# A change to a kernel

A Trainium2 kernel in raw Bass. Each change is traced through the code before it is run; then its result is given, and at the end why.

## The inputs

From the reference program:

~~~python
kernel_name = 'mk_vit_tower_d2_tok_img256_r4_6ba091'
~~~

The reference program's inputs, by name, type and shape:

~~~text
x: float32 [64, 3, 224, 224]
L0_tok_W: float32 [64, 768]
L0_tok_b: float32 [64]
L0_attn_Wq: float32 [512, 64]
L0_attn_Wk: float32 [64, 64]
L0_attn_Wv: float32 [64, 64]
L0_attn_Wo: float32 [64, 512]
L0_ffn_Wg: float32 [8, 64]
L0_ffn_bg: float32 [8]
L0_ffn_W1: float32 [8, 256, 64]
L0_ffn_b1: float32 [8, 256]
L0_ffn_W2: float32 [8, 64, 256]
L0_ffn_b2: float32 [8, 64]
L1_attn_ln1_g: float32 [64]
L1_attn_ln1_b: float32 [64]
L1_attn_Wx: float32 [64, 256]
L1_attn_bx: float32 [256]
L1_attn_Wq: float32 [32, 4]
L1_attn_Wk: float32 [32, 4]
L1_attn_Wv: float32 [32, 32]
L1_attn_Wo: float32 [256, 64]
L1_attn_bo: float32 [64]
L1_attn_ln2_g: float32 [64]
L1_attn_ln2_b: float32 [64]
L1_attn_W1: float32 [64, 256]
L1_attn_b1: float32 [256]
L1_attn_W2: float32 [256, 64]
L1_attn_b2: float32 [64]
L1_ffn_attention_mask: float32 [8, 1, 1, 1024]
L1_ffn_wr: float32 [64, 1]
L1_ffn_br: float32 [1]
L1_ffn_w1: float32 [64, 256]
L1_ffn_b1: float32 [256]
L1_ffn_w2: float32 [256, 64]
L1_ffn_b2: float32 [64]
~~~

## The kernel

This version passes the check below. Parts that the changes do not touch are left out, as marked.

~~~python
from contextlib import ExitStack
import numpy as np
import concourse.bass as bass
from concourse import mybir
F32 = mybir.dt.float32
F32R = mybir.dt.float32r
ALU = mybir.AluOpType
ACT = mybir.ActivationFunctionType
AX_X = mybir.AxisListType.X
C = 64
PATCH = 16
SIDE = 14
TOK = SIDE * SIDE
CH = TOK // 2
G = 4
PAIR = 2 * TOK
IMG_ROW = 64
HALF_PX = PATCH // 2
QUADS = 8
HEADS = 8
EXPERTS = 8
EP = EXPERTS // 2
HCH = 2 * EXPERTS
# ... lines 24 to 29 stand in the diff
DEPTH1 = 4
WO_AFTER = 2
DEPTH = 5
def at_least(eng, sem, value):
    if isinstance(value, int) and value <= 0:
        return
    eng.wait_ge(sem, value)
def wait_apart(eng, waits, sem, value):
    at_least(eng, sem, value)
    if not isinstance(value, int):
        eng.sem_inc(waits, 1)
class Links:
    def __init__(self, eng, sem, j, n):
        self.eng, self.sem, self.base, self.n, self.k = eng, sem, j * n, n, 0
    def mark(self, ins):
        self.k += 1
        ins.then_inc(self.sem, 1)
    def wait(self):
        self.eng.wait_ge(self.sem, self.base + self.k)
    def link(self, ins):
        self.mark(ins)
        self.wait()
# ... lines 52 to 56 left out
def vit_tower(nc, a, out):
    B = a["x"].shape[0]
    NP = B // 2
    with ExitStack() as ctx:
        def sb(name, shape, dt=F32):
            return ctx.enter_context(nc.sbuf_tensor(name, shape, dt))
        def sem(name):
            return ctx.enter_context(nc.semaphore(name))
        bank = [ctx.enter_context(nc.psum_tensor(f"bank{i}", [128, 512], F32)) for i in range(8)]
        v_dram = nc.dram_tensor("v_scratch", (NP, 2, C, TOK), F32, kind="Internal").ap()
        ctx_dram = nc.dram_tensor("ctx_scratch", (NP, 2, TOK, HEADS * C), F32, kind="Internal").ap()
        ident = sb("ident", [128, 128])
        ident2 = sb("ident2", [128, C])
        pick = sb("pick", [C, EP, 2, C])
        pick_r = sb("pick_r", [C, EP, 2 * C], F32R)
        tie_tok = sb("tie_tok", [CH, 2, TOK])
        tie_exp = sb("tie_exp", [CH, EXPERTS, EXPERTS])
        eps = sb("eps", [CH, G])
        half = sb("half", [CH, G])
# ... lines 76 to 79 left out
        wg_hi, wg_lo = sb("wg_hi", [128, EXPERTS], F32R), sb("wg_lo", [128, EXPERTS], F32R)
# ... lines 81 to 105 left out
        bg_b = sb("bg_b", [CH, EXPERTS])
# ... lines 107 to 109 left out
        wv_n, wg_n = sb("wv_n", [C, 2 * C]), sb("wg_n", [EXPERTS, 2 * C])
# ... lines 111 to 117 left out
        h_t = sb("h_t", [128, TOK])
# ... lines 119 to 125 left out
        v_lin = sb("v_lin", [128, TOK])
# ... lines 127 to 131 left out
        psum_ = [sb(f"psums{c}", [CH, HEADS]) for c in range(2)]
        rsum = [sb(f"rsum{c}", [CH, HEADS]) for c in range(2)]
        prob = [sb(f"prob{c}", [128, HEADS * TOK]) for c in range(2)]
        prob_t = [sb(f"prob_t{c}", [128, 2 * HEADS * CH]) for c in range(2)]
        ctx_sb = [sb(f"ctx_sb{c}", [CH, HEADS * C]) for c in range(2)]
        ctx_r = [sb(f"ctx_r{m}", [128, 4, TOK]) for m in range(2)]
        hid = sb("hid", [128, 2, 4, PAIR])
        x_px = hid[:, :, :, :].rearrange("p a b t -> p (a b t)").rearrange("p (m q t) -> p m q t", m=2, q=HALF_PX)
        w1_n = hid[:, :, :, :].rearrange("p a b t -> p (a b t)")[:, 0:HCH * 2 * C].rearrange("p (q c) -> p q c", q=HCH)
        w2_n = prob_t[1][:, 0:EP * 256].rearrange("p (q n) -> p q n", q=EP)
        wtok_n = prob[0][0:C, 0:3 * PATCH * PATCH]
        wq_n = prob[1][0:C, 0:2 * HEADS * C].rearrange("p (n c) -> p n c", n=HEADS)
# ... lines 144 to 150 stand in the diff
        gsum = sb("gsum", [CH, G])
        comb = sb("comb", [CH, G, EXPERTS])
        comb2 = sb("comb2", [CH, G, C])
        comb_t = sb("comb_t", [C, PAIR], F32R)
        comb_b = prob[0][:, :].rearrange("p (q t) -> p q t", q=EP)
        prod = prob[1][:, :].rearrange("p (q t) -> p q t", q=EP)
        x_m, x_l1, x_l2, x_l3 = (x_parts[:, k * PAIR:(k + 1) * PAIR] for k in range(4))
        turned = prob_t[0][0:CH, 0:3 * G * 2 * C].rearrange("p (k g d c) -> p k g d c", k=3, g=G, d=2)
        y_m, y_2, x4 = (turned[:, k] for k in range(3))
        tie_w = prob_t[1][0:CH, 0:G * TOK].rearrange("p (g t) -> p g t", g=G)
        w_b = prob_t[1][0:CH, G * TOK:G * TOK + PAIR]
        base3 = prob_t[1][0:CH, G * TOK + PAIR:G * TOK + PAIR + G * C].rearrange("p (g c) -> p g c", g=G)
        fx, h4, o_t, o_sb = (ctx_sb[k // 2][:, :].rearrange("p (k g c) -> p k g c", k=2, g=G)[:, k % 2] for k in range(4))
        hid2, hid3 = (ctx_r[m][:, :, :].rearrange("p (k m) t -> p k (m t)", k=2) for m in range(2))
        x3 = sb("x3", [CH, G, C])
        x3b = sb("x3b", [CH, G, C])
# ... lines 167 to 173 stand in the diff
        q_t = sb("q_t", [C, 2, CH])
        kx = sb("kx", [C + 1, 2, 32])
        m_t = sb("m_t", [C, 2, LH, LR])
        m_bd = sb("m_bd", [C, 2, C])
        base2 = sb("base2", [CH, G, C])
        w_i = sb("w_i", [CH, G])
        rank_w = sb("rank_w", [CH, G])
        w_sel = sb("w_sel", [CH, G])
        S = {}
        def sems(names):
            for n in names.split():
                S[n] = sem(n)
        sems("w_first w_loaded consts_ready zeroed setup_mm setup_done setup_link")
        for n in NORMS:
            sems(f"ln_{n} pow_{n}")
        sems("x_ld0 x_ld1 x_spread tok_ready tok_stored h0_ready h0_stored xt_ready xt_stored v_ready v_stored "
# ... lines 190 to 196 stand in the diff
        sems("l2_xt l2_hi l2_split l2_ff l2_gelu l2_out l2_h4 l2_base")
        sems("l3_xt l3_hi l3_split l3_w l3_wb l3_wi l3_wis l3_rank l3_ff l3_gelu l3_out l3_t l3_mul l3_fin l3_base "
             "l3_stored")
        v_ld = (S["v_ld0"], S["v_ld1"])
        x_ld = (S["x_ld0"], S["x_ld1"])
        ctx_wr, ctx_ld = (S["ctx_wr0"], S["ctx_wr1"]), (S["ctx_ld0"], S["ctx_ld1"])
        GATE_LINKS, KLINKS, QLINKS = 12, 3, 6
        SETUP = ["tok0", "tok1", "a0", "a1", "wv", "wo", "wg", "w1_0", "w1_1", "w1_2", "w1_3", "w2_0", "w2_1",
                 "wx", "bfull", "wqk", "qb", "kb", "vt", "u0", "u1", "u2", "u3", "b1m"]
        idx = {n: k for k, n in enumerate(SETUP)}
        def sbank(name):
            return bank[idx[name] % 8]
        def g_cols(g):
            c, m = g // 2, g % 2
            return slice(m * TOK + c * CH, m * TOK + (c + 1) * CH)
# ... lines 212 to 229 left out
        def weight_loads():
# ... lines 231 to 233 left out
            for k in range(2):
                w = slice(k * C, (k + 1) * C)
# ... lines 236 to 258 left out
            for i in range(4):
                r = slice(LD * i, LD * (i + 1))
# ... lines 261 to 276 left out
        def _(sp):
# ... lines 278 to 292 left out
            def read_ctx(j, m):
# ... lines 294 to 296 left out
                src = ctx_dram[j, m].rearrange("s n -> (s n)").rearrange("(k p t) -> p k t", k=4, t=TOK)
# ... lines 298 to 307 left out
                def at(lag, step, *args):
                    if live(lag):
                        step(i - lag, *args)
# ... lines 311 to 316 left out
                at(2, read_v, 1)
                at(2, read_v, 0)
                at(3, write_ctx, 2)
                at(3, write_ctx, 3)
                at(3, read_ctx, 0)
            run_lagged(sp, NP, DEPTH1, body1)
            for j in range(0, NP):
                sp.wait_ge(S["l3_fin"], j + 1)
                for c in range(2):
                    dst = out.rearrange("(j m) (c p) d -> j c p m d", m=2, c=2)[j, c]
                    sp.dma_start(dst, o_sb[:, 2 * c:2 * c + 2, :]).then_inc(S["l3_stored"], 16)
            sp.wait_ge(S["l3_stored"], 32 * NP)
# ... lines 329 to 335 stand in the diff
            nc.gpsimd.affine_select(out=ident[:], in_=ident[:], compare_op=ALU.not_equal, fill=1.0, base=0,
                                    pattern=[[-1, 128]], channel_multiplier=1).then_inc(S["consts_ready"], 1)
            nc.gpsimd.affine_select(out=tie_tok[:], in_=tie_tok[:], compare_op=ALU.is_gt, fill=0.0, base=0,
                                    pattern=[[CH, 2], [-1, TOK]], channel_multiplier=1).then_inc(S["consts_ready"], 1)
            nc.gpsimd.affine_select(out=tie_exp[:], in_=tie_exp[:], compare_op=ALU.is_gt, fill=0.0, base=0,
                                    pattern=[[1, 8], [-1, 8]], channel_multiplier=0).then_inc(S["consts_ready"], 1)
            for k, base in ((10, 0), (12, -C)):
                pool.wait_ge(S["consts_ready"], k)
                nc.gpsimd.affine_select(out=pick[:], in_=pick[:], compare_op=ALU.not_equal, fill=1.0,
                                        base=base // 2, pattern=[[-2, EP], [-1, 2], [0, C]],
                                        channel_multiplier=1).then_inc(S["consts_ready"], 1)
                nc.gpsimd.affine_select(out=ident2[:], in_=ident2[:], compare_op=ALU.not_equal, fill=1.0, base=base,
                                        pattern=[[-1, C]], channel_multiplier=1).then_inc(S["consts_ready"], 1)
            def rstd_pow(j, n):
                pool.wait_ge(S[f"ln_{n}"], LN[n] * j + 2)
                at_least(pool, S[f"pow_{n}"], POW[n] * j)
                nc.gpsimd.tensor_tensor(ve[n][:, :], mv[n][:, :, 1], eps[:, :], ALU.add).then_inc(S[f"pow_{n}"], 1)
                pool.wait_ge(S[f"pow_{n}"], POW[n] * j + 1)
                nc.gpsimd.tensor_tensor(rstd[n][:, :], ve[n][:, :], half[:, :], ALU.pow).then_inc(S[f"pow_{n}"], 1)
            def norm_apply(j, n):
                tt = nc.gpsimd.tensor_tensor
                scale = rstd[n][:, :].unsqueeze(2).to_broadcast([CH, G, C])
# ... lines 358 to 365 left out
                tt(dst[:, :, :], h[:, j], mv[n][:, :, 0:1].to_broadcast([CH, G, C]),
                   ALU.subtract).then_inc(S[f"pow_{n}"], 1)
                pool.wait_ge(S[f"pow_{n}"], POW[n] * j + 3)
                if n == "3":
                    tt(x3[:, :, :], x3[:, :, :], scale, ALU.mult).then_inc(S["ln_3"], 1)
                else:
                    at_least(pool, S["xm_t"], j)
                    for k in range(2):
                        tt(y_m[:, :, k, :], centred[:, :, :], scale, ALU.mult).then_inc(S["ln_m"], 1)
            def finish_pair(j):
# ... lines 376 to 378 left out
                nc.gpsimd.tensor_tensor(o_sb[:, :, :], o_t[:, :, :], base3[:, :, :], ALU.add).then_inc(S["l3_fin"], 1)
            pool.wait_ge(S["consts_ready"], 14)
            def spread_x(j, k):
                m, half = k // 2, k % 2
# ... lines 383 to 389 left out
                dst = x_px[IMG_ROW * half:IMG_ROW * (half + 1), m, :, :].rearrange("p q (r c) -> p r c q", r=SIDE)
                nc.gpsimd.tensor_copy(dst, src[:, :, :, HALF_PX * half:HALF_PX * (half + 1)])\
                    .then_inc(S["x_spread"], 1)
            def pow_a(j):
                pool.wait_ge(S["x_spread"], min(4 * j + 5, 4 * NP))
                rstd_pow(j, "a")
            def body1(i, live):
                def at(lag, step, *args):
                    if live(lag):
                        step(i - lag, *args)
                at(2, spread_x, 1)
                at(2, spread_x, 2)
                at(2, spread_x, 3)
                at(1, spread_x, 0)
# ... lines 404 to 417 stand in the diff
                    pool.wait_ge(S["prod_sum"], 3 * j + ep - 1)
                nc.gpsimd.tensor_tensor(prod[:, 0, :], prod[:, 0, :], prod[:, ep, :],
                                        ALU.add).then_inc(S["prod_sum"], 1)
            def base_mlp(j):
                pool.wait_ge(S["l1_fx"], j + 1)
                at_least(pool, S["l2_h4"], j)
                nc.gpsimd.tensor_tensor(base2[:, :, :], h[:, j], fx[:, :, :], ALU.add).then_inc(S["l2_base"], 1)
                pool.wait_ge(S["l2_base"], 2 * j + 1)
                nc.gpsimd.tensor_tensor(base2[:, :, :], base2[:, :, :],
                                        mb2_b[:, :].unsqueeze(1).to_broadcast([CH, G, C]),
                                        ALU.add).then_inc(S["l2_base"], 1)
            def base_ffn(j):
                pool.wait_ge(S["ln_6"], LN["6"] * (j + 1))
                at_least(pool, S["l3_fin"], j)
                nc.gpsimd.tensor_tensor(base3[:, :, :], x4[:, :, 0, :], h4[:, :, :], ALU.add).then_inc(S["l3_base"], 1)
            def base_attn(j):
                pool.wait_ge(S["ln_3"], LN["3"] * (j + 1))
                at_least(pool, S["l1_fx"], j)
                nc.gpsimd.tensor_tensor(x3b[:, :, :], x3[:, :, :],
                                        bo_b[:, :].unsqueeze(1).to_broadcast([CH, G, C]),
# ... lines 438 to 444 stand in the diff
            def body(i, live):
                def at(lag, step, *args):
                    if live(lag):
                        step(i - lag, *args)
                at(5, base_ffn)
                at(2, rstd_pow, "3")
                at(2, norm_apply, "3")
                at(4, rstd_pow, "6")
                at(2, rstd_pow, "4")
                at(3, rstd_pow, "5")
                at(0, rstd_pow, "m")
                at(3, base_mlp)
                at(0, norm_apply, "m")
                at(1, sum_experts, 1)
                at(2, base_attn)
                at(5, route)
# ... lines 461 to 467 stand in the diff
            pe.wait_ge(S["w_first"], 16 * N_FIRST)
            pe.wait_ge(S["consts_ready"], 14)
            def begin(name, *needs):
                at_least(pe, S["setup_done"], idx[name] - 7)
                for n in needs:
                    pe.wait_ge(S["setup_done"], idx[n] + 1)
            def done(ins):
                ins.then_inc(S["setup_mm"], 1)
            def mm(o, l, r, start=True, stop=True):
                return nc.tensor.matmul(o, l, r, start=start, stop=stop)
            def flat(t):
                return t[:, :, :, :].rearrange("p g k c -> p g (k c)")
            w_view = wtok_n.rearrange("e (k q) -> e q k", q=PATCH)
            for b in range(2):
                begin(f"tok{b}")
                o = sbank(f"tok{b}")[0:48, :].rearrange("p (q e) -> p q e", e=C)
                for q in range(8):
                    last = nc.tensor.transpose(o[:, q, :], w_view[:, 8 * b + q, :], ident[0:C, 0:C])
# ... lines 486 to 492 left out
            done(nc.tensor.transpose(sbank("wv")[:, 0:C], wv_n[:, :], ident[0:C, 0:C]))
            begin("wo")
            for k in range(4):
                last = nc.tensor.transpose(sbank("wo")[:, k * C:(k + 1) * C], wo_n[:, k * 128:(k + 1) * 128],
                                           ident[0:C, 0:C])
            done(last)
            begin("wg")
            done(nc.tensor.transpose(sbank("wg")[:, 0:EXPERTS], wg_n[:, :], ident[0:EXPERTS, 0:EXPERTS]))
            for b in range(4):
                begin(f"w1_{b}")
                for k in range(4):
                    last = nc.tensor.transpose(sbank(f"w1_{b}")[:, k * 128:(k + 1) * 128],
                                               w1_n[:, 4 * b + k, :], ident[:, :])
                done(last)
            for b in range(2):
                begin(f"w2_{b}")
                for k in range(4):
                    ep, hc = 2 * b + k // 2, k % 2
                    last = nc.tensor.transpose(sbank(f"w2_{b}")[:, k * 128:(k + 1) * 128],
                                               w2_n[:, ep, hc * 128:(hc + 1) * 128], ident[:, :])
# ... lines 513 to 515 left out
            for k in range(2):
                last = nc.tensor.transpose(sbank("wx")[:, k * C:(k + 1) * C], wx_n[:, k * 128:(k + 1) * 128],
                                           ident[0:C, 0:C])
# ... lines 519 to 530 left out
            for k in range(2):
                last = mm(sbank("qb")[0:CH, 0:32], wxa[:, k, C:C + 1].to_broadcast([128, CH]), bdq[:, k, :],
# ... lines 533 to 542 left out
            for i in range(4):
                begin(f"u{i}", "vt")
                r = slice(LD * i, LD * (i + 1))
# ... lines 546 to 556 left out
            def tok_part(j, q0, q1):
# ... lines 558 to 561 left out
                for q in range(q0, q1):
                    for m in range(2):
                        last = mm(bank[0][m * C:(m + 1) * C, 0:TOK], w_tok[:, q, :], x_px[:, m, q, :],
# ... lines 565 to 567 left out
            def h0_turn(j):
                pe.wait_ge(S["tok_stored"], j + 1)
                for c in range(2):
                    last = nc.tensor.transpose(bank[0][0:CH, 256 + c * 128:256 + (c + 1) * 128],
                                               h_t[:, c * CH:(c + 1) * CH], ident[:, :])
                last.then_inc(S["h0_ready"], 1)
            def turn_norm(y, o, ln, j, ready):
                pe.wait_ge(S[ln], LN[ln[3:]] * (j + 1))
                for g in range(G):
                    last = nc.tensor.transpose(o[:, g_cols(g)], y[:, g, 0:2 * C], ident[0:CH, 0:CH])
                last.then_inc(S[ready], 1)
            def v_mm(j):
                pe.wait_ge(S["xt_stored"], j + 1)
                for m in range(2):
                    r = slice(m * C, (m + 1) * C)
                    last = mm(bank[0][r, 0:TOK], wv_t[r, :], x_a[j % 2][r, m * TOK:(m + 1) * TOK])
                last.then_inc(S["v_ready"], 1)
            def g_mm(j, k):
                pe.wait_ge(S["xt_stored"], j + 1)
                free_slot(pe, "g", j, k)
                for odd, b in enumerate(slot_banks("g", j, k)):
                    r = slice(odd * C, (odd + 1) * C)
                    mm(bank[b][:, 0:PAIR], a_w[r, k, :], x_a[j % 2][r, :]).then_inc(S["g_ready"], 1)
            def scores(j, q):
# ... lines 592 to 596 left out
                for i in range(2):
                    for odd in range(2):
                        r = slice(odd * C, (odd + 1) * C)
                        last = mm(bank[banks[odd]][0:CH, i * TOK:(i + 1) * TOK],
                                  g_sb[j % 2][r, 2 * hh + i, m * TOK + c * CH:m * TOK + (c + 1) * CH],
                                  x_a[j % 2][r, m * TOK:(m + 1) * TOK])
# ... lines 603 to 605 left out
            def turn_probs(j, u, k):
# ... lines 607 to 612 left out
                for q in range(4):
                    last = nc.tensor.transpose(bank[PT_BANK[t % 2]][0:CH, q * CH:(q + 1) * CH],
                                               p[:, 4 * hh + q, tc * CH:(tc + 1) * CH], ident[0:CH, 0:CH])
# ... lines 616 to 628 left out
            def turn_ctx(j, u):
                pe.wait_ge(S["pv_kept"], 4 * j + u + 1)
                for q in range(4):
                    last = nc.tensor.transpose(bank[7][0:CH, q * 128:(q + 1) * 128], ctx_t[:, q * CH:(q + 1) * CH],
                                               ident[:, :])
# ... lines 634 to 649 left out
                def at(lag, step, *args):
                    if live(lag):
                        step(i - lag, *args)
# ... lines 653 to 698 left out
            def gate_mm(j):
                pe.wait_ge(S["xm_split"], j + 1)
                for g in range(G):
                    o = bank[4][0:CH, PAIR + g * EXPERTS:PAIR + (g + 1) * EXPERTS]
                    mm(o, x_m[:, g_cols(g)], wg_hi[:, :], start=True, stop=False)
                    last = mm(o, x_m[:, g_cols(g)], wg_lo[:, :], start=False, stop=True)
                last.then_inc(S["gate_ready"], 1)
            def turn_gate(j):
                wait_apart(pe, S["pe_waits"], S["gate_link"], GATE_LINKS * (j + 1))
                for g in range(G):
                    last = nc.tensor.transpose(bank[4][0:C, g_cols(g)], comb2[:, g, :], ident[0:CH, 0:CH])
                last.then_inc(S["comb_ready"], 1)
            def spread_gate(j, ep):
                if ep == 0:
                    pe.wait_ge(S["comb_stored"], j + 1)
                else:
                    pe.wait_ge(S["cb_stored"], EP * j + ep)
                mm(bank[4][:, 0:PAIR], pick_r[:, ep, :], comb_t[:, :]).then_inc(S["cb_ready"], 1)
            def ff1(j, u):
                for q in (2 * u, 2 * u + 1):
                    if q == 0:
                        pe.wait_ge(S["xm_split"], j + 1)
                    at_least(pe, S["relu_done"], HCH * j + q - 1)
                    mm2(bank[q % 2][:, 0:PAIR], w1_hi[:, q, :], w1_lo[:, q, :], x_m[:, :]).then_inc(S["ff1_ready"], 1)
# ... lines 723 to 732 left out
            def moe_out(j):
                pe.wait_ge(S["prod_sum"], 3 * j + 3)
                for g in range(G):
                    last = mm(bank[2][0:CH, g * C:(g + 1) * C], prod[:, 0, g_cols(g)], ident2[:, :])
                last.then_inc(S["moe_ready"], 1)
            def l1_k(j):
                pe.wait_ge(S["l1_split"], j + 1)
                mm2(bank[5][0:32, 0:PAIR], wqk_hi[:, 32:64], wqk_lo[:, 32:64], x_l1[:, :]).then_inc(S["l1_k"], 1)
            def l1_q(j):
                pe.wait_ge(S["l1_kb"], j + 1)
                for g in range(G):
                    o = bank[5][0:CH, g * 32:(g + 1) * 32]
                    mm(o, x_l1[:, g_cols(g)], wqk_hi[:, 0:32], start=True, stop=False)
# ... lines 746 to 752 stand in the diff
                                               kl[:, m, c * CH:(c + 1) * CH], ident[0:32, 0:32])
                last.then_inc(S["l1_kt"], 1)
            def l1_g(j):
                pe.wait_ge(S["l1_kts"], j + 1)
                for m in range(2):
                    for c in range(2):
                        last = mm(bank[5][0:C + 1, 256 + m * 32:256 + (m + 1) * 32], n3[:, 2 * c + m, C:2 * C + 1],
                                  k_t[:, 2 * c + m, :], start=(c == 0), stop=(c == 1))
                last.then_inc(S["l1_g"], 1)
            def l1_qt(j):
                pe.wait_ge(S["l1_gs"], j + 1)
                wait_apart(pe, S["pe_waits"], S["l1_qlink"], QLINKS * (j + 1))
                q = ql[:, :, :].rearrange("p (c n) r -> p c (n r)", c=2)
                for c in range(2):
                    last = nc.tensor.transpose(bank[5][0:C, c * CH:(c + 1) * CH], q[:, c, :], ident[0:CH, 0:CH])
# ... lines 768 to 772 left out
            def l1_mt(j):
                wait_apart(pe, S["pe_waits"], S["l1_ms"], j + 1)
                nc.tensor.transpose(bank[5][0:C, 384:384 + C], m_t[:, :, :, :].rearrange("p m n r -> p (m n r)"),
                                    ident[0:C, 0:C]).then_inc(S["l1_mt"], 1)
            def l1_attn(j):
                pe.wait_ge(S["l1_mts"], 2 * (j + 1))
                pe.wait_ge(S["l1_qts"], j + 1)
                for c in range(2):
                    last = mm(bank[5][0:CH, c * 128:(c + 1) * 128], q_t[:, c, :],
                              m_bd[:, :, :].rearrange("p m o -> p (m o)"))
# ... lines 783 to 800 left out
            def l3_wi(j):
                wait_apart(pe, S["pe_waits"], S["l3_wb"], j + 1)
                for g in range(G):
                    last = nc.tensor.transpose(bank[7][0:CH, 400 + g:401 + g], w_b[0:1, g_cols(g)], ident[0:1, 0:1])
                last.then_inc(S["l3_wi"], 1)
            def turn_xm(j):
                at_least(pe, S["cb_stored"], EP * j)
                turn_norm(flat(y_m), bank[4], "ln_m", j, "xm_t")
# ... lines 809 to 829 left out
                def at(lag, step, *args):
                    if live(lag):
                        step(i - lag, *args)
# ... lines 833 to 873 left out
        def _(act):
# ... lines 875 to 883 left out
            def exps(j, u, k):
# ... lines 885 to 890 left out
                for i in range(2):
                    n = 4 * (k // 2) + 2 * i + k % 2
                    last = nc.scalar.activation(prob[c][0:CH, n * TOK:(n + 1) * TOK],
                                                bank[b][0:CH, i * TOK:(i + 1) * TOK], ACT.Exp,
# ... lines 895 to 910 left out
            def store_tok(j):
                act.wait_ge(S["tok_ready"], j + 1)
                at_least(act, S["h0_ready"], j)
                nc.scalar.activation(h_t[:, :], bank[0][:, 0:TOK], ACT.Identity,
# ... lines 915 to 918 left out
                def at(lag, step, *args):
                    if live(lag):
                        step(i - lag, *args)
# ... lines 922 to 952 left out
            def relu(j, q):
                ep = q // 4
                act.wait_ge(S["ff1_ready"], HCH * j + q + 1)
# ... lines 956 to 959 left out
            def store_comb(j):
                act.wait_ge(S["comb_ready"], j + 1)
                at_least(act, S["cb_ready"], EP * j)
                nc.scalar.activation(comb_t[:, :], bank[4][0:C, 0:PAIR], ACT.Copy).then_inc(S["comb_stored"], 1)
            def store_gate(j, ep):
                act.wait_ge(S["cb_ready"], EP * j + ep + 1)
                at_least(act, S["prod_done"], EP * (j - 1) + ep + 1)
                nc.scalar.activation(comb_b[:, ep, :], bank[4][:, 0:PAIR], ACT.Copy).then_inc(S["cb_stored"], 1)
            def k_bias_add(j):
                act.wait_ge(S["l1_k"], j + 1)
                at_least(act, S["l1_kt"], j)
                nc.scalar.activation(kl[:, :, :], bank[5][0:32, 0:PAIR].rearrange("p (m t) -> p m t", m=2),
                                     ACT.Identity, bias=k_bias[:, :]).then_inc(S["l1_kb"], 1)
            def k_exp(j):
                act.wait_ge(S["l1_klink"], KLINKS * j + 1)
                for m in range(2):
                    last = nc.scalar.activation(kl[:, m, :], kl[:, m, :], ACT.Exp, bias=kmax[:, m:m + 1],
                                                accum_out=ksum[:, m:m + 1])
                last.then_inc(S["l1_kexp"], 1)
            def q_exp(j):
                act.wait_ge(S["l1_qlink"], QLINKS * j + 3)
                nc.scalar.activation(ql[:, :, :], ql[:, :, :], ACT.Exp).then_inc(S["l1_qexp"], 1)
            def gate_exp(j):
                act.wait_ge(S["gate_link"], GATE_LINKS * j + 3)
# ... lines 984 to 990 stand in the diff
                act.wait_ge(S[ff], 2 * j + k + 1)
                if k == 0:
                    at_least(act, S[out_sem], j)
                nc.scalar.activation(hid_t[:, k, :], bank[b][:, 0:PAIR], func,
                                     bias=bias[:, k:k + 1]).then_inc(S[done], 1)
            def l2_gelu(j, k):
                gelu(j, k, 6, "l2_ff", "l2_gelu", hid2, m1_bias, ACT.Gelu, "l2_out")
            def l3_gelu(j, k):
                gelu(j, k, 7, "l3_ff", "l3_gelu", hid3, fb1_c, ACT.Gelu_apprx_tanh, "l3_out")
            def hi_xm(j):
                hi_part(j, x_m, 4, "xm_t", "xm_hi", "ff1_ready", HCH * j)
# ... lines 1002 to 1007 left out
            def body2(i, live):
                def at(lag, step, *args):
                    if live(lag):
                        step(i - lag, *args)
# ... lines 1012 to 1029 left out
                at(0, gate_exp)
# ... lines 1031 to 1047 left out
        def _(dve):
            V = nc.vector
            def tt(o, x, y, op):
                return V.tensor_tensor(o, x, y, op)
# ... lines 1052 to 1054 left out
            for t in (w_tok[:], bdq[:], bdk[:], bdv[:], m_bd[:]):
                zero.mark(V.memset(t, 0.0))
            zero.mark(V.memset(comb2[:], 0.0))
            zero.mark(V.memset(n3[:, :, 2 * C:2 * C + 1], 1.0))
            zero.mark(V.memset(g1_aug[C:C + 1, :], 1.0))
            zero.wait()
            dve.wait_ge(S["consts_ready"], 14)
            zero.mark(V.tensor_copy(pick_r[:, :, :], pick[:, :, :, :].rearrange("p q r d -> p q (r d)")))
# ... lines 1063 to 1067 left out
            def split(hi, lo, src, scalar):
                zero.link(V.tensor_scalar(hi, src, scalar, None, ALU.mult))
                return V.scalar_tensor_tensor(out=lo, in0=src, scalar=scalar, in1=hi.bitcast(F32), op0=ALU.mult,
                                              op1=ALU.subtract)
# ... lines 1072 to 1075 left out
            scale = float(np.float32(1.0) / np.sqrt(HEADS).astype(np.float32))
            for b in range(2):
                start(f"a{b}")
                for r in range(2):
                    p = slice(r * C, (r + 1) * C)
                    own = sbank(f"a{b}")[p, 256 * r:256 * (r + 1)].rearrange("p (n c) -> p n c", n=2)[:, :, 0:C]
                    last = V.tensor_scalar(a_w[p, b, :].rearrange("p (n c) -> p n c", n=2), own, scale, None, ALU.mult)
                    if r == 0:
                        zero.mark(last)
# ... lines 1085 to 1091 left out
            finish(split(wg_hi[:, :], wg_lo[:, :], sbank("wg")[:, 0:EXPERTS], 1.0))
            for b in range(4):
                start(f"w1_{b}")
                w = slice(4 * b, 4 * b + 4)
# ... lines 1096 to 1102 left out
            for i in range(4):
                r = slice(LD * i, LD * (i + 1))
                for k in range(2):
                    n = 4 * k + i
                    zero.mark(V.tensor_copy(bdq[r, k, n * LR:(n + 1) * LR], q1_n[r, :]))
                    zero.mark(V.tensor_copy(bdk[r, k, n * LR:(n + 1) * LR], k1_n[r, :]))
                zero.mark(V.tensor_copy(bdv[r, r], v1_n[r, :]))
            zero.wait()
            start("wx")
            wx_t = sbank("wx")[:, 0:2 * C].rearrange("p (k c) -> p k c", k=2)
            zero.mark(V.tensor_copy(wx_dup[:, :, 0:C], wx_t))
            zero.mark(V.tensor_copy(wx_dup[:, :, C:2 * C], wx_t))
            finish(V.tensor_copy(wxa[:, :, 0:C], wx_t))
            start("bfull")
            finish(tt(wxa[:, :, C], sbank("bfull")[:, 0:2], bx_c[:, :], ALU.add))
# ... lines 1118 to 1125 left out
            for i in range(4):
                start(f"u{i}")
                finish(V.tensor_scalar(u_w[:, i::4, :],
                                       sbank(f"u{i}")[0:C + 1, 0:2 * C].rearrange("p (k o) -> p k o", k=2),
                                       g1_aug[:, 0:1], None, ALU.mult))
            start("b1m")
            zero.mark(tt(m1_bias[:, :], sbank("b1m")[:, 0:2], mb1_c[:, :], ALU.add))
            split_m = split(m1_hi[:, :], m1_lo[:, :], m1_n[:, :], g2_dup[:, 0:1])
            zero.mark(split_m)
            zero.mark(split(f1_hi[:, :], f1_lo[:, :], f1_n[:, :], 1.0))
            zero.link(V.tensor_copy(wr_hi[:, :], wr_n[:, 0:1].to_broadcast([128, CH])))
            finish(tt(wr_lo[:, :], wr_n[:, 0:1].to_broadcast([128, CH]), wr_hi[:, :].bitcast(F32), ALU.subtract))
            zero.wait()
            V.engine_nop().then_inc(S["setup_done"], 1)
            def ln_stats(n, j, src, ready, ready_at):
# ... lines 1141 to 1146 left out
                L.mark(last)
# ... lines 1148 to 1150 left out
                L.mark(last)
            def ln_apply(n, j, src, dst, free=None, free_at=0):
# ... lines 1153 to 1155 left out
                for g in range(G):
                    o, x = dst(g), src(g)
                    if len(o.shape) == 3:
                        x = x.unsqueeze(1).to_broadcast([CH, 2, C])
                    last = V.tensor_scalar(o, x, mv[n][:, g, 0:1], rstd[n][:, g:g + 1], ALU.subtract, ALU.mult)
                last.then_inc(S[f"ln_{n}"], 1)
            def lo_part(j, dst, b, hi, split_sem):
                dve.wait_ge(S[hi], j + 1)
                tt(dst[C:128, :], bank[b][C:128, 0:PAIR], dst[C:128, :].bitcast(F32),
                   ALU.subtract).then_inc(S[split_sem], 1)
# ... lines 1166 to 1182 left out
            def invert_sums(j, u):
# ... lines 1184 to 1186 left out
                V.reciprocal(rsum[c][:, :], psum_[c][:, :]).then_inc(S["recip_done"], 1)
            def normalise(j, u):
# ... lines 1189 to 1192 left out
                tt(ctx_sb[c][:, :].rearrange("p (h q d) -> p h q d", h=2, q=4),
                   bank[7][0:CH, :].rearrange("p (q h d) -> p h q d", h=2, q=4),
                   rsum[c][:, :].rearrange("p (h q) -> p h q", h=2).unsqueeze(3).to_broadcast([CH, 2, 4, C]),
                   ALU.mult).then_inc(S["ctx_norm"], 1)
# ... lines 1197 to 1200 left out
            def store_v(j):
                dve.wait_ge(S["v_ready"], j + 1)
                at_least(dve, S["v_written"], 16 * j)
                V.tensor_copy(v_lin[:, :], bank[0][:, 0:TOK]).then_inc(S["v_stored"], 1)
            def add_attention(j):
                dve.wait_ge(S["wo_ready"], j + 1)
                dve.wait_ge(S["h0_stored"], j + 1)
                tt(h[:, j], bank[0][0:CH, 0:256].rearrange("p (g c) -> p g c", g=G), h[:, j],
                   ALU.add).then_inc(S["wo_added"], 1)
# ... lines 1210 to 1218 left out
                def at(lag, step, *args):
                    if live(lag):
                        step(i - lag, *args)
# ... lines 1222 to 1263 left out
            def weigh(j, ep):
                dve.wait_ge(S["ff2_ready"], EP * j + ep + 1)
                dve.wait_ge(S["cb_stored"], EP * j + ep + 1)
                if ep == 0:
                    at_least(dve, S["moe_ready"], j)
                V.scalar_tensor_tensor(out=prod[:, ep, :], in0=bank[2 + ep % 2][:, 0:PAIR], scalar=b2_c[:, ep:ep + 1],
                                       in1=comb_b[:, ep, :], op0=ALU.add, op1=ALU.mult).then_inc(S["prod_done"], 1)
            def gate_scores(j):
                L = Links(dve, S["gate_link"], j, GATE_LINKS)
                dve.wait_ge(S["gate_ready"], j + 1)
                L.link(tt(gs[:, :, :], bank[4][0:CH, PAIR:PAIR + 32].rearrange("p (g e) -> p g e", g=G),
                          bg_b[:, :].unsqueeze(1).to_broadcast([CH, G, EXPERTS]), ALU.add))
                L.link(V.tensor_reduce(gmax[:, :], gs[:, :, :], AX_X, ALU.max, negate=True))
# ... lines 1277 to 1288 stand in the diff
                                              op0=ALU.is_lt, op1=ALU.mult))
                L.link(V.tensor_reduce(gsum[:, :], gexp[:, :, :], AX_X, ALU.add))
                L.link(V.reciprocal(gmax[:, :], gsum[:, :]))
                L.link(tt(comb[:, :, :], gexp[:, :, :], gmax[:, :].unsqueeze(2).to_broadcast([CH, G, EXPERTS]),
                          ALU.mult))
                at_least(dve, S["comb_ready"], j)
                L.link(V.tensor_copy(comb2[:, :, 0:EXPERTS].bitcast(F32R), comb[:, :, :]))
                L.mark(tt(comb2[:, :, 32:32 + EXPERTS], comb[:, :, :], comb2[:, :, 0:EXPERTS], ALU.subtract))
                L.end()
            def add_experts(j):
                dve.wait_ge(S["moe_ready"], j + 1)
                tt(h[:, j], bank[2][0:CH, 0:256].rearrange("p (g c) -> p g c", g=G), h[:, j],
                   ALU.add).then_inc(S["moe_added"], 1)
            def k_max(j):
                dve.wait_ge(S["l1_kb"], j + 1)
# ... lines 1304 to 1313 stand in the diff
                dve.wait_ge(S["l1_q"], j + 1)
                at_least(dve, S["l1_m"], j)
                L.link(tt(qv, bank[5][0:CH, 0:128].rearrange("p (g n) -> p g n", g=G),
                          q_bias[:, :].unsqueeze(1).to_broadcast([CH, G, 32]), ALU.add))
                L.link(V.tensor_reduce(qmax[:, :], ql[:, :, :], AX_X, ALU.max, negate=True))
                L.link(tt(ql[:, :, :], ql[:, :, :], qmax[:, :].unsqueeze(2).to_broadcast([CH, G * LH, LR]), ALU.add))
            def q_norm(j):
                L = Links(dve, S["l1_qlink"], j, QLINKS)
                L.k = 3
                dve.wait_ge(S["l1_qexp"], j + 1)
                L.link(V.tensor_reduce(qmax[:, :], ql[:, :, :], AX_X, ALU.add))
                L.link(V.reciprocal(qmax[:, :], qmax[:, :]))
                L.mark(tt(ql[:, :, :], ql[:, :, :], qmax[:, :].unsqueeze(2).to_broadcast([CH, G * LH, LR]), ALU.mult))
                L.end()
            def store(j, dst, src, ready, done, free=None):
                dve.wait_ge(S[ready], j + 1)
                if free:
                    at_least(dve, S[free], j)
                V.tensor_copy(dst, src).then_inc(S[done], 1)
# ... lines 1333 to 1356 stand in the diff
            def tokens(b):
                return bank[b][0:CH, 0:256].rearrange("p (g c) -> p g c", g=G)
            def store_k_t(j):
                store(j, k_t[:, :, :], bank[5][0:CH, 128:256].rearrange("p (g n) -> p g n", g=G), "l1_kt", "l1_kts",
                      "l1_g")
            def store_kx(j):
                store(j, kx[:, :, :], bank[5][0:C + 1, 256:320].rearrange("p (m n) -> p m n", m=2), "l1_g", "l1_gs",
                      "l1_m")
            def store_qm(j):
                store(j, q_t[:, :, :], bank[5][0:C, 0:TOK].rearrange("p (c t) -> p c t", c=2), "l1_m", "l1_qts",
                      "l1_attn")
                store(j, m_t[:, :, :, :].rearrange("p m n r -> p n m r"),
                      bank[5][0:C, 320:384].rearrange("p (n m r) -> p n m r", n=LH, m=2), "l1_m", "l1_ms", "l1_mt")
            def store_w_i(j):
                store(j, w_i[:, :], bank[7][0:CH, 400:404], "l3_wi", "l3_wis")
            def add_fx(j):
# ... lines 1373 to 1376 left out
                tt(fx[:, :, :], tokens(5), x3b[:, :, :], ALU.add).then_inc(S["l1_fx"], 1)
            def add_h4(j):
# ... lines 1379 to 1381 left out
                tt(h4[:, :, :], tokens(6), base2[:, :, :], ALU.add).then_inc(S["l2_h4"], 1)
            def add_b2(j):
                dve.wait_ge(S["l3_out"], j + 1)
                at_least(dve, S["l3_fin"], j)
                tt(o_t[:, :, :], tokens(7), fb2_b[:, :].unsqueeze(1).to_broadcast([CH, G, C]),
                   ALU.add).then_inc(S["l3_t"], 1)
# ... lines 1388 to 1406 left out
            def lo_xm(j):
                lo_part(j, x_m, 4, "xm_hi", "xm_split")
# ... lines 1409 to 1414 left out
            def body2(i, live):
                def at(lag, step, *args):
                    if live(lag):
                        step(i - lag, *args)
# ... lines 1419 to 1425 left out
                at(1, gate_scores)
                at(0, norm_stats, "m")
                at(3, store_kx)
                at(2, add_experts)
                at(5, store_w_i)
                at(2, norm_stats, "3")
                at(1, gate_weights)
                at(4, add_h4)
                at(3, store_qm)
                at(4, norm_stats, "6")
                at(3, store_m)
# ... lines 1437 to 1449 stand in the diff
                at(5, add_b2)
                at(3, lo_l2)
            run_lagged(dve, NP, DEPTH, body2)
_INS = ["x", "L0_tok_W", "L0_tok_b", "L0_attn_Wq", "L0_attn_Wk", "L0_attn_Wv", "L0_attn_Wo", "L0_ffn_Wg", "L0_ffn_bg",
        "L0_ffn_W1", "L0_ffn_b1", "L0_ffn_W2", "L0_ffn_b2", "L1_attn_ln1_g", "L1_attn_ln1_b", "L1_attn_Wx",
        "L1_attn_bx", "L1_attn_Wq", "L1_attn_Wk", "L1_attn_Wv", "L1_attn_Wo", "L1_attn_bo", "L1_attn_ln2_g",
        "L1_attn_ln2_b", "L1_attn_W1", "L1_attn_b1", "L1_attn_W2", "L1_attn_b2", "L1_ffn_attention_mask", "L1_ffn_wr",
        "L1_ffn_br", "L1_ffn_w1", "L1_ffn_b1", "L1_ffn_w2", "L1_ffn_b2"]
_UNUSED = {"L1_ffn_attention_mask"}
def kernel(**inputs):
    import numpy as _np
# ... lines 1461 to 1471 left out
    shape = (inputs["x"].shape[0], TOK, C)
# ... lines 1473 to 1476 left out
~~~

## The check

Each version is built for the chip and then run in the instruction-level simulator with its race detector on. The run must end, and the outputs must be finite and agree with the reference within bounds. A version can fail by a data race, a semaphore race, a deadlock, NaN or inf, wrong values, a read of memory that it has not written, or a refusal by the build. The simulator fills memory that was never written with NaN and refuses most reads of bytes that still belong to an earlier tile.

## Change 1, to the kernel above

~~~diff
--- before.py
+++ after.py
@@ -24,6 +24,7 @@
 LH, LR, LD = 8, 4, 32
 KEEP = TOK // 2 - 1
 EPS = 1e-5
+TIE = -float(np.finfo(np.float32).tiny)
 POOL_NORMS = "m3"
 LN = {"a": 3, "m": 4, "3": 3, "4": 3, "5": 3, "6": 3}
 POW = {n: 3 if n in POOL_NORMS else 2 for n in LN}
@@ -144,7 +145,6 @@
         wo_n = prob_t[0][0:C, 0:512]
         gs = sb("gs", [CH, G, EXPERTS])
         above = sb("above", [CH, G, EXPERTS, EXPERTS])
-        tied = sb("tied", [CH, G, EXPERTS, EXPERTS])
         rank_e = sb("rank_e", [CH, G, EXPERTS])
         gmax = sb("gmax", [CH, G])
         gexp = sb("gexp", [CH, G, EXPERTS])
@@ -167,7 +167,7 @@
         centred = sb("centred", [CH, G, C])
         n3 = sb("n3", [CH, G, 2 * C + 1])
         kl = sb("kl", [32, 2, TOK])
-        kmax, ksum, krec = sb("kmax", [32, 2]), sb("ksum", [32, 2]), sb("krec", [32, 2])
+        kmax, ksum, krec = sb("kmax", [32, 2]), sb("ksum", [32, 2]), sb("krec", [64, 1])
         k_t = sb("k_t", [CH, G, 32])
         ql = sb("ql", [CH, G * LH, LR])
         qmax = sb("qmax", [CH, G * LH])
@@ -190,7 +190,7 @@
              "v_written v_ld0 v_ld1 g_ready g_kept scores_ready max_ready exp_done pt_ready pt_dve pt_act "
              "pv_ready pv_kept back_ready ctx_norm ctx_wr0 ctx_wr1 ctx_ld0 ctx_ld1 wo_ready wo_added recip_done")
         sems("sp_waits pe_waits dve_waits")
-        sems("xm_t xm_hi xm_split gate_ready gate_link gate_rank gate_exp comb_ready comb_stored cb_ready cb_stored ff1_ready "
+        sems("xm_t xm_hi xm_split gate_ready gate_link gate_exp comb_ready comb_stored cb_ready cb_stored ff1_ready "
              "relu_done ff2_ready prod_done prod_sum moe_ready moe_added")
         sems("l1_xt l1_hi l1_split l1_k l1_kb l1_klink l1_kexp l1_kt l1_kts l1_q l1_qlink l1_qexp "
              "l1_qts l1_g l1_gs l1_m l1_ms l1_mt l1_mts l1_attn l1_fx l1_x3b l1_zero")
@@ -329,7 +329,7 @@
         @block.gpsimd
         def _(pool):
             k = 0
-            for t, v in ((ident, 0.0), (ident2, 0.0), (tie_tok, 1.0), (tie_exp, 1.0), (half, -0.5), (eps, EPS), (pick, 0.0)):
+            for t, v in ((ident, 0.0), (ident2, 0.0), (tie_tok, TIE), (tie_exp, TIE), (half, -0.5), (eps, EPS), (pick, 0.0)):
                 nc.gpsimd.memset(t[:], v).then_inc(S["consts_ready"], 1)
                 k += 1
             pool.wait_ge(S["consts_ready"], k)
@@ -404,14 +404,6 @@
                 at(2, pow_a)
             pool.wait_ge(S["setup_done"], idx["w1_3"] + 1)
             run_lagged(pool, NP, DEPTH1, body1)
-            def gate_ranks(j):
-                pool.wait_ge(S["gate_link"], GATE_LINKS * j + 5)
-                nc.gpsimd.tensor_tensor(tied[:, :, :, :], tied[:, :, :, :],
-                                        tie_exp[:, :, :].unsqueeze(1).to_broadcast([CH, G, EXPERTS, EXPERTS]),
-                                        ALU.mult).then_inc(S["gate_rank"], 1)
-                pool.wait_ge(S["gate_rank"], 2 * j + 1)
-                nc.gpsimd.tensor_tensor(above[:, :, :, :], above[:, :, :, :], tied[:, :, :, :],
-                                        ALU.add).then_inc(S["gate_rank"], 1)
             def sum_experts(j, ep):
                 pool.wait_ge(S["prod_done"], EP * j + ep + 1)
                 if ep > 1:
@@ -438,7 +430,7 @@
                                         ALU.add).then_inc(S["l1_x3b"], 1)
             def route(j):
                 pool.wait_ge(S["l3_t"], j + 1)
-                pool.wait_ge(S["l3_rank"], 9 * j + 9)
+                pool.wait_ge(S["l3_rank"], 5 * j + 5)
                 nc.gpsimd.tensor_tensor(o_t[:, :, :], o_t[:, :, :],
                                         w_sel[:, :].unsqueeze(2).to_broadcast([CH, G, C]),
                                         ALU.mult).then_inc(S["l3_mul"], 1)
@@ -461,7 +453,6 @@
                 at(5, finish_pair)
                 at(1, sum_experts, 2)
                 at(1, sum_experts, 3)
-                at(0, gate_ranks)
             run_lagged(pool, NP, DEPTH, body)
         @block.tensor
         def _(pe):
@@ -746,7 +737,8 @@
                     last = mm(o, x_l1[:, g_cols(g)], wqk_lo[:, 0:32], start=False, stop=True)
                 last.then_inc(S["l1_q"], 1)
             def l1_kt(j):
-                wait_apart(pe, S["pe_waits"], S["l1_klink"], KLINKS * (j + 1))
+                pe.wait_ge(S["l1_kexp"], j + 1)
+                pe.wait_ge(S["l1_qlink"], QLINKS * j + 1)
                 for g in range(G):
                     c, m = g // 2, g % 2
                     last = nc.tensor.transpose(bank[5][0:CH, 128 + g * 32:128 + (g + 1) * 32],
@@ -984,7 +976,7 @@
                 nc.scalar.activation(gexp[:, :, :], gexp[:, :, :], ACT.Exp).then_inc(S["gate_exp"], 1)
             def router_bias(j):
                 act.wait_ge(S["l3_w"], j + 1)
-                at_least(act, S["l3_rank"], 9 * j)
+                at_least(act, S["l3_rank"], 5 * j)
                 nc.scalar.activation(w_b[:, :], bank[7][0:CH, 0:PAIR], ACT.Identity,
                                      bias=br_b[:, :]).then_inc(S["l3_wb"], 1)
             def gelu(j, k, b, ff, done, hid_t, bias, func, out_sem):
@@ -1277,12 +1269,13 @@
                 L.mark(tt(gexp[:, :, :], gs[:, :, :], gmax[:, :].unsqueeze(2).to_broadcast([CH, G, EXPERTS]), ALU.add))
                 other = gs[:, :, :].unsqueeze(2).to_broadcast([CH, G, EXPERTS, EXPERTS])
                 own = gs[:, :, :].unsqueeze(3).to_broadcast([CH, G, EXPERTS, EXPERTS])
-                L.mark(tt(above[:, :, :, :], other, own, ALU.is_gt))
-                L.mark(tt(tied[:, :, :, :], other, own, ALU.is_equal))
+                L.link(tt(above[:, :, :, :], other, own, ALU.subtract))
+                L.mark(tt(above[:, :, :, :], above[:, :, :, :],
+                          tie_exp[:, :, :].unsqueeze(1).to_broadcast([CH, G, EXPERTS, EXPERTS]), ALU.is_gt))
             def gate_weights(j):
                 L = Links(dve, S["gate_link"], j, GATE_LINKS)
                 L.k = 5
-                dve.wait_ge(S["gate_rank"], 2 * j + 2)
+                L.wait()
                 L.link(V.tensor_reduce(rank_e[:, :, :], above[:, :, :, :], AX_X, ALU.add))
                 dve.wait_ge(S["gate_exp"], j + 1)
                 L.link(V.scalar_tensor_tensor(out=gexp[:, :, :], in0=rank_e[:, :, :], scalar=1.5, in1=gexp[:, :, :],
@@ -1304,10 +1297,8 @@
                 V.tensor_reduce(kmax[:, :], kl[:, :, :], AX_X, ALU.max, negate=True).then_inc(S["l1_klink"], 1)
             def k_norm(j):
                 dve.wait_ge(S["l1_kexp"], j + 1)
-                V.reciprocal(krec[:, :], ksum[:, :]).then_inc(S["l1_klink"], 1)
-                dve.wait_ge(S["l1_klink"], KLINKS * j + 2)
-                tt(kl[:, :, :], kl[:, :, :], krec[:, :].unsqueeze(2).to_broadcast([32, 2, TOK]),
-                   ALU.mult).then_inc(S["l1_klink"], 1)
+                for m in range(2):
+                    V.reciprocal(krec[32 * m:32 * m + 32, :], ksum[:, m:m + 1]).then_inc(S["l1_klink"], 1)
             qv = ql[:, :, :].rearrange("p (g n) r -> p g (n r)", g=G)
             def q_shift(j):
                 L = Links(dve, S["l1_qlink"], j, QLINKS)
@@ -1333,24 +1324,20 @@
             def store_m(j):
                 dve.wait_ge(S["l1_mt"], j + 1)
                 at_least(dve, S["l1_attn"], j)
+                dve.wait_ge(S["l1_klink"], KLINKS * (j + 1))
                 for m in range(2):
-                    V.tensor_copy(m_bd[32 * m:32 * m + 32, m, :],
-                                  bank[5][32 * m:32 * m + 32, 384:384 + C]).then_inc(S["l1_mts"], 1)
-            def rank_ties(j):
+                    r = slice(32 * m, 32 * m + 32)
+                    V.tensor_scalar(m_bd[r, m, :], bank[5][r, 384:384 + C], krec[r, 0:1], None,
+                                    ALU.mult).then_inc(S["l1_mts"], 1)
+            def rank_tokens(j):
                 dve.wait_ge(S["l3_wis"], j + 1)
                 for g in range(G):
                     c, m = g // 2, g % 2
                     V.scalar_tensor_tensor(out=tie_w[:, g, :], in0=w_b[:, m * TOK:(m + 1) * TOK], scalar=w_i[:, g:g + 1],
-                                           in1=tie_tok[:, c, :], op0=ALU.is_equal, op1=ALU.mult)\
-                        .then_inc(S["l3_rank"], 1)
-            def rank_tokens(j):
-                for g in range(G):
-                    c, m = g // 2, g % 2
-                    dve.wait_ge(S["l3_rank"], 9 * j + g + 1)
-                    V.scalar_tensor_tensor(out=tie_w[:, g, :], in0=w_b[:, m * TOK:(m + 1) * TOK], scalar=w_i[:, g:g + 1],
-                                           in1=tie_w[:, g, :], op0=ALU.is_gt, op1=ALU.add,
+                                           in1=tie_tok[:, c, :], op0=ALU.subtract, op1=ALU.is_gt,
                                            accum_out=rank_w[:, g:g + 1]).then_inc(S["l3_rank"], 1)
-                dve.wait_ge(S["l3_rank"], 9 * j + 8)
+            def select_tokens(j):
+                dve.wait_ge(S["l3_rank"], 5 * j + 4)
                 at_least(dve, S["l3_mul"], j)
                 V.scalar_tensor_tensor(out=w_sel[:, :], in0=rank_w[:, :], scalar=KEEP - 0.5, in1=w_i[:, :],
                                        op0=ALU.is_lt, op1=ALU.mult).then_inc(S["l3_rank"], 1)
@@ -1437,13 +1424,13 @@
                 at(2, norm_stats, "4")
                 at(3, add_fx)
                 at(3, norm_stats, "5")
-                at(5, rank_ties)
+                at(5, rank_tokens)
                 at(2, norm_apply, "4")
                 at(3, norm_apply, "5")
                 at(1, weigh, 0)
                 at(2, lo_l1)
                 at(1, weigh, 1)
-                at(5, rank_tokens)
+                at(5, select_tokens)
                 at(2, k_max)
                 at(4, norm_apply, "6")
                 at(2, q_shift)
~~~

### Trace

**Step 1, the diff in order.**
- `TIE = -tiny` is added.
- `tied` goes. `krec` becomes [64,1].
- Semaphore `gate_rank` goes.
- Pool memsets `tie_tok` and `tie_exp` to `TIE` instead of 1.0.
- Pool `gate_ranks` goes, with its call at lag 0.
- `route` waits `l3_rank` 5j+5, and `router_bias` waits 5j.
- `l1_kt` waits `l1_kexp` and `l1_qlink` instead of `l1_klink`.
- `gate_scores` builds `above` by subtract, then is_gt against `tie_exp`. `gate_weights` waits on `gate_link`.
- `k_norm` makes two reciprocals and leaves `kl` alone. `store_m` multiplies by `krec`.
- `rank_ties` and the old `rank_tokens` fold into one pass, and `select_tokens` is split off.

**Step 2, tie constants.** affine_select keeps `TIE` in `tie_tok` where `CH*c + p - t > 0`, which is an earlier token, and fills 0.0 elsewhere, own token included. `tie_exp` keeps `TIE` where the own expert exceeds the other. An equal earlier entry gives 0 > -tiny, true. An equal later entry gives 0 > 0, false. The own entry gives 0 > 0, false. Unequal fp32 values keep the sign of their difference, and only a subnormal negative difference could be miscounted, which scores of ordinary size do not make. -tiny is a normal fp32. The ranks equal the old ones.

**Step 3, gate count.** `gate_scores` gives gs 1, gmax 2, gexp 3, subtract 4, is_gt 5. `gate_weights` starts at k=5 and gives 6 to 12, and `GATE_LINKS` is 12. For j=0 `gate_exp` waits 3 and `turn_gate` 12. For j=1 they wait 15 and 24. Could 3 be reached without gexp? The subtract follows gexp on one queue, which is strict FIFO, so no.
The in-place is_gt reads `above` after `L.link` waited for 4. `L.wait()` waits 12j+5 before the reduce. Operands are three free dims each, the same shapes as before, and start at partition 0. The last index of `other` is the other expert, matching `tie_exp`'s inner -1.

**Step 4, waits lost with `gate_ranks`, Pool side.** At the end of Pool trip i the old wait 12i+5 implied that DVE had completed its trip i, since `at(1, gate_scores)` runs pair i in trip i+1. Does any Pool write lean on that? The candidate is `x3`, written by `norm_apply "3"` for pair i-1 in trip i+1, while DVE `norm_apply "4"` for pair i-2 may read it in trip i. Pool first runs `rstd_pow "3"`, waiting `ln_3` ≥ 3(i-1)+2. That comes from DVE's `norm_stats "3"` in trip i+1, after the reader. Closed. `y_m` has `xm_t`, `base2` has `l2_h4`, `base3` has `l3_fin`, `x3b` has `l1_fx`. First-trip writes came before `gate_ranks(0)` in any case.

**Step 5, the DVE side.** `gate_rank` 2j+2 told DVE that Pool trip j was over. Is `fx` safe? `add_fx(j)` runs in trip j+3, and Pool `base_mlp(j-1)` reads `fx` in trip j+2. `at(4, add_h4)` comes first in DVE trip j+3 and consumes `base2` of pair j-1; its wait lines are left out, so they are not quoted. However, for the last pair, trip NP+2 has no live `gate_weights`, so the old kernel too needed another order there. `prod` is covered: `weigh(j,0)` waits `moe_ready` j, and `moe_out` waited `prod_sum` 3j+3. `mv["m"]` is covered by `gate_ready`, which descends from the finished normalisation.

**Step 6, k chain.** `KLINKS` is 3: `k_max` 1, two reciprocals 2 and 3. `k_exp(1)` waits 4, which needs `k_norm(0)` done, so `ksum` is not overwritten early. `l1_kt` reads `kl` after `l1_kexp` j+1. Is bank 5 free for its write? ACT's read ended before `l1_q`, by `l1_kb`. DVE's read of the q scores is qlink increment 6j+1, and `pe.wait_ge(S["l1_qlink"], QLINKS * j + 1)` covers it. Without that line PE would collide with DVE in bank 5. The next `k_bias_add` waits `l1_kt`.
The sequencer form changes from `wait_apart` to two plain waits; `l1_attn` has two plain waits with loop-dependent values as well.

**Step 7, deadlock or stale `krec`.** `store_m` waits `l1_klink` 3(j+1). The position of `k_norm` is in left-out lines. The passing kernel's `l1_kt` needed all three increments before `store_k_t`, which feeds `l1_g`, `store_kx`, `store_qm` and then `store_m`; hence `k_norm(j)` stands ahead of `store_m(j)` on DVE. No cycle. `krec` is overwritten by `k_norm(j+1)` only after `k_max(j+1)`, which follows `store_m(j)` in the body, and `k_exp`. `add_fx(j)`, consuming `l1_attn(j)` which waited `l1_mts`, also lies between.

**Step 8, k algebra.** Row 32m+(n r) of the transposed block depends linearly on row (n r) of `kl` for image m, the ones column of `n3` included, since its row of `kx` scales too. `krec[32m+p]` is 1/`ksum[p,m]`. `m_bd[r, m]` gets exactly that factor. Exponentials are at most 1 and sums at most 196, so nothing overflows.
Legality: the reciprocal reads partitions 0..31 and writes 32..63 for m=1. The Trainium skill's Vector page tracks the start quadrants of inputs and outputs separately, and only two SBUF tensor inputs in unlike quadrants make the hang case; here there is one. `tensor_scalar` has one PSUM input, an SBUF [32,1] scalar on the same partitions and an SBUF output, which is legal. All 64 rows of `krec` are written before the first read.

**Step 9, token ranks.** Increments are 4 passes plus 1 select, 5 in all. j=0: select waits 4, route 5. j=1: `router_bias` waits 5, select 9, route 10. `rank_w`, `w_i` and `w_b` are reused only after `router_bias(j+1)`'s wait and `l3_wis`. The final-select wait covers the accumulator outputs.
Does `accum_out` sum when op1 is is_gt? Before, op1 was add, so the printed code cannot tell a fixed sum from a reduce by op1. The Trainium skill does not say for this instruction. A sum of the outputs is the plain reading of an accumulator output, but this remains open. `w_b - w_i` is exactly 0 for equal values, and `tie_w` is now only a discarded output.

**Step 10, forecast.** No certain fault was found. The riskiest new access is PE's earlier write of bank 5 in `l1_kt`, closed by the `l1_qlink` wait. The main remaining doubt is `accum_out` with is_gt, which would show as wrong values; next is some hidden line that leaned on the removed waits. A pass is expected.

Verdict before the run: it passes the check (chance of passing: 80 in 100).

### Result

The version passed the check. It also gave the right result on a Trainium2 chip.

## Why change 1 passed

A near version failed with a data race:

~~~text
PsumBankConflict: PSUM bank conflict (core 0): PE WRITE(bank5) and the earlier DVE READ(bank5) both use PSUM bank 5, partitions 0-31, and nothing orders them: the earlier instruction is DVE instruction #1784 and engine PE is only synchronized with DVE instructions through #1783.
Prior Instruction I-28099 : DVE TensorTensor wait:S[l1_q]>=1 out=[dt.float32@ql_set:[[128, 98], [1, 128]]] in=[dt.float32@bank5_set:[[512, 98], [1, 128]], dt.float32@q_bias_set:[[32, 98], [0, 4], [1, 32]]] op=AluOpType.add  update:S[l1_qlink]++1
[cut]
~~~

From that version to this one:

~~~diff
--- before.py
+++ after.py
@@ -739,4 +739,5 @@
             def l1_kt(j):
                 pe.wait_ge(S["l1_kexp"], j + 1)
+                pe.wait_ge(S["l1_qlink"], QLINKS * j + 1)
                 for g in range(G):
                     c, m = g // 2, g % 2
~~~

The easiest break is PSUM bank 5 in `l1_kt`. The change takes the kl multiply out of `k_norm`, so the key transpose no longer needs `KLINKS * (j + 1)` and waits for `l1_kexp` instead. That semaphore comes from `k_exp`, whose printed wait on DVE is `KLINKS * j + 1`, the increment of `k_max`. DVE reads the q scores from `bank[5][0:CH, 0:128]` only later, in `q_shift`, so `l1_kexp` does not cover that read.

The near version had only the `l1_kexp` wait. Its message names the DVE TensorTensor that reads bank5 and `q_bias` and increments `l1_qlink`, instruction #1784, while PE is synchronized only through #1783 (likely `k_max`). The PE side is not named; it is likely the `l1_kt` transpose, which writes `bank[5][0:CH, 128 + g * 32:128 + (g + 1) * 32]`. The columns differ, but the message's rule, and the Trainium skill's PSUM page, count bank and partitions, not columns.

`pe.wait_ge(S["l1_qlink"], QLINKS * j + 1)` waits for exactly that read, the first q link of pair j. Before the change, the wait for all three k links likely gave the order; the place of `k_norm` on DVE is not printed.

The trace in hindsight. The forecast was right. Step 6 decided it: it names bank 5, the read at 6j+1 and the wait that covers it, and the near version's run confirms the collision. The result settles step 9's doubt: `accum_out` with is_gt gives the needed count, in the simulator and on the chip. Step 7 rested partly on the left-out place of `k_norm`, inferred from the old wait. Step 8's linearity runs through the left-out body that fills `m_t`, and step 5 through the left-out wait of `add_h4`; the pass agrees with all three.

To carry over. When a wait is replaced because its data dependency went away, list what else it ordered on the same PSUM bank, other columns included, and check that the new waits reach the last read by the other engine.
